# A change to a kernel

A Trainium2 kernel in raw Bass. Each change is traced through the code before it is run; then its result is given, and at the end why.

## The inputs

From the reference program:

~~~python
kernel_name = 'mk_gps_d2_gnn_r8_6b84e8'
~~~

The reference program's inputs, by name, type and shape:

~~~text
x: float32 [1250, 768]
src: int32 [20000]
dst: int32 [20000]
L0_gnn_W: float32 [64, 64]
L0_gnn_attn_l: float32 [1, 12, 64]
L0_gnn_attn_r: float32 [1, 12, 64]
L0_gnn_W_res: float32 [64, 64]
L0_mix_w_qkv: float32 [768, 2304]
L0_mix_w_proj: float32 [768, 768]
L0_mix_b_proj: float32 [768]
L0_ffn_router_w: float32 [8, 768]
L0_ffn_router_b: float32 [8]
L0_ffn_expert_w: float32 [8, 768, 768]
L0_ffn_expert_b: float32 [8, 768]
L1_gnn_W1: float32 [768, 768]
L1_gnn_b1: float32 [768]
L1_gnn_W2: float32 [768, 768]
L1_gnn_b2: float32 [768]
L1_mix_w_qkv: float32 [768, 2304]
L1_mix_w_proj: float32 [768, 768]
L1_mix_b_proj: float32 [768]
L1_ffn_Wg: float32 [8, 768]
L1_ffn_bg: float32 [8]
L1_ffn_W1: float32 [8, 768, 384]
L1_ffn_b1: float32 [8, 384]
L1_ffn_W2: float32 [8, 384, 768]
L1_ffn_b2: float32 [8, 768]
~~~

## The kernel

This version passes the check below. Parts that the changes do not touch are left out, as marked.

~~~python
import concourse.bass as bass
from concourse import mybir
F32 = mybir.dt.float32
FR = mybir.dt.float32r
BF16 = mybir.dt.bfloat16
F16 = mybir.dt.float16
I32 = mybir.dt.int32
U32 = mybir.dt.uint32
ALU = mybir.AluOpType
ACT = mybir.ActivationFunctionType
AX = mybir.AxisListType
P = 128
N = 1250
NT, T = 10, 125
C = 768
KC = C // P
# ... lines 17 to 23 left out
NE = 8
# ... lines 25 to 44 left out
DEN_AT = {3: (1, 3), 7: (5, 7), 9: (9,)}
RSLOTS = 3
DCH = [(0, 4), (4, 4), (8, 2)]
# ... lines 48 to 54 stand in the diff
class Jobs:
    def __init__(self):
        self.owner, self.at = [], {}
    def add(self, name, owners):
        self.at[name] = len(self.owner)
        self.owner += owners
    def filled(self, m):
        return sum(o is not None for o in self.owner[:m + 1])
    def emptied(self, who, m):
        return sum(o == who for o in self.owner[:m + 1])
def plan_jobs():
# ... lines 66 to 90 left out
    for L in (1, 2, 3):
# ... lines 92 to 97 left out
        else:
# ... lines 99 to 107 left out
            j.add("v1", [v] * 18)
            j.add("dinv", [v] * 3)
            j.add("proj1", [v] * 20)
# ... lines 111 to 123 stand in the diff
    J = plan_jobs()
    cursor = [(nc.sbuf_base + 63) // 32 * 32]
    def sb(name, shape, dt=F32):
        n = 1
        for s in shape[1:]:
            n *= s
        n *= 2 if dt in (BF16, F16) else 4
        t = nc.alloc_sbuf_tensor_at(name, shape, dt, offset=cursor[0])
        cursor[0] += (n + 31) // 32 * 32
        return t[:]
    PS = nc.alloc_psum_tensor("PS", [P, 8, 512], F32)[:]
    X = sb("X", [T, NT, C])
    xt_base = cursor[0]
    XT = sb("XT", [P, KC, N])
    at_base = cursor[0]
    AT = sb("AT", [T, NT, N], FR)
    ident = sb("ident", [P, P])
# ... lines 141 to 155 left out
    before = sb("before", [T, T], BF16)
    onesb = sb("onesb", [T, T], BF16)
    runs = sb("runs", [T, NE, NT])
# ... lines 159 to 165 stand in the diff
    base = cursor[0]
    top = nc.sbuf_usable_end // 32 * 32
    cursor[0] = top - XNB * C * 4
    XN = sb("XN", [T, XNB, C])
    cursor[0] = top - XNB * C * 4
    ARW = sb("ARW", [AR, N])
    cursor[0] = top - XNB * C * 4
# ... lines 173 to 177 left out
    cursor[0] = top - XNB * C * 4 - 8192
# ... lines 179 to 189 left out
    cursor[0] = base
# ... lines 191 to 196 left out
    cursor[0] = small
    QT = sb("QT", [P, KC, N])
    cursor[0] = at_base
# ... lines 200 to 205 left out
    cursor[0] = base
    RBS1 = sb("RB_1", [T, 2, DMAX])
    cursor[0] = base
# ... lines 209 to 214 left out
    cursor[0] = rb_base = base + 5024 + 4 * 2 * DMAX * 4 + 2 * DMAX * 4 + 4 * P * 4 + 64
    RBS = [sb("RB_0", [T, 2, DMAX])]
# ... lines 217 to 222 stand in the diff
    assert cursor[0] <= ut_base + 4 * DMAX * 4
    OHS = [OHA[:, k] for k in range(SLOTS // 2)] + [OHB[:, k] for k in range(SLOTS // 2)]
    cursor[0] = top - XNB * C * 4 - 8192 - 3904
# ... lines 226 to 237 left out
    cursor[0] = base + 5024
# ... lines 239 to 243 left out
    cursor[0] = top - XNB * C * 4 - 8192
# ... lines 245 to 247 left out
    cursor[0] = small
# ... lines 249 to 253 left out
    EB4 = sb("EB4", [T, 4, NE])
    POS = sb("POS", [T, NT, 2])
# ... lines 256 to 261 stand in the diff
    DROW = sb("DROW", [1, N])
    TOK = sb("TOK", [P, ETC])
# ... lines 264 to 270 left out
    cursor[0] = xt_base
# ... lines 272 to 275 left out
    cursor[0] = at_base
# ... lines 277 to 281 left out
    cursor[0] = small
# ... lines 283 to 288 left out
    cursor[0] = yg_base
    BB1 = sb("BB1", [T, 2, C])
    assert cursor[0] <= top - XNB * C * 4
    cursor[0] = top - XNB * C * 4 - YB[3] * C * 4
# ... lines 293 to 295 left out
    cursor[0] = gt_base
# ... lines 297 to 302 left out
    cursor[0] = base + KC * C * 4
    HH = sb("HH", [T, 2, NT, C], FR)
    hf_base = cursor[0]
    assert hf_base >= yg_base + 2 * C * 4
# ... lines 307 to 312 stand in the diff
    assert cursor[0] <= top - XNB * C * 4
    cursor[0] = top - 5024
    DB = sb("DB", [P, N])
    sem = nc.alloc_semaphore
    x_in = [sem(f"x_in{g}") for g in range(len(XGROUPS))]
    e_in, gw_in, c_in = sem("e_in"), sem("gw_in"), sem("c_in")
    w_in = [sem("w_in0"), sem("w_in1")]
    consts = sem("consts")
    pe_filled, act_emptied, dve_emptied = sem("pe_filled"), sem("act_emptied"), sem("dve_emptied")
    ln_var, ln_std, xn_ready = sem("ln_var"), sem("ln_std"), sem("xn_ready")
    wide_ready, edge_f, ranged, table_ready = sem("wide_ready"), sem("edge_f"), sem("ranged"), sem("table_ready")
    oh_ready, oh_free, acc_done, arow_ready, tr_filled, tr_emptied = (sem(s) for s in (
        "oh_ready", "oh_free", "acc_done", "arow_ready", "tr_filled", "tr_emptied"))
    vz_ready, gmax_ready, arw_ready, r_exp, r_out, f_ready = (sem(s) for s in (
        "vz_ready", "gmax_ready", "arw_ready", "r_exp", "r_out", "f_ready"))
    wbd_ready, wbd_zero, iota_done = sem("wbd_ready"), sem("wbd_zero"), sem("iota_done")
    w_ready, w_left, acc_full, ut_ready, fin_pe, rdn_ready, n1_ready, fin_dve, pool_step = (sem(s) for s in (
        "w_ready", "w_left", "acc_full", "ut_ready", "fin_pe", "rdn_ready", "n1_ready", "fin_dve", "pool_step"))
    rb_in = [sem(f"rb_in{b}") for b in range(RSLOTS)]
    kexp, qexp, kvb_zero = sem("kexp"), sem("qexp"), sem("kvb_zero")
    gexp_in, gexp_out, gates_ready = sem("gexp_in"), sem("gexp_out"), sem("gates_ready")
    w_used, sum_step = sem("w_used"), sem("sum_step")
# ... lines 335 to 342 stand in the diff
    misc_in = sem("misc_in")
    y_cleared = sem("y_cleared")
    stage_done = sem("stage_done")
    xn_out = [sem(f"xn_out{b}") for b in range(XNB)]
    sel_ready, ranked, tab_ready, y_all = sem("sel_ready"), sem("ranked"), sem("tab_ready"), sem("y_all")
    eb_in = sem("eb_in")
    yg_in = {L: [sem(f"yg_in{L}{b}") for b in range(YB[L])] for L in (1, 3)}
    xg_in, turned_n, xgt_ready, y_filled, y_free, ys_out, yg_used, hid_filled, hid_summed, hid_ready, ht_filled, \
        ht_ready = ({L: [sem(f"{n}{L}{b}") for b in range(2)] for L in (1, 3)} for n in (
# ... lines 352 to 357 left out
    def bank(m):
        return PS[:, m % 8, :]
# ... lines 360 to 382 left out
    last = lambda name, n: J.at[name] + n - 1
# ... lines 384 to 387 left out
    def _(sp):
# ... lines 389 to 408 left out
        def unit_left(u):
            sp.wait_ge(pe_filled, J.filled(used[u]))
# ... lines 411 to 433 left out
        for n, (w, b) in enumerate(((rwT, rb), (fgT, fbg))):
            sp.dma_start(RWS[:, n], w.rearrange("(k p) e -> p k e", p=P)).then_inc(small_in, 16)
            sp.dma_start(RBI[:, n], b.partition_broadcast(T)).then_inc(small_in, 16)
# ... lines 437 to 449 left out
        sp.wait_ge(fin_dve, len(UNITS))
# ... lines 451 to 454 left out
        sp.wait_ge(pe_filled, J.filled(J.at["q1a_0"]))
# ... lines 456 to 479 left out
    def _(pool):
        nc.gpsimd.memset(ident, 0.0).then_inc(pool_step, 1)
        pool.wait_ge(pool_step, 1)
        nc.gpsimd.affine_select(out=ident, in_=ident, compare_op=ALU.not_equal, fill=1.0, base=0,
# ... lines 484 to 491 left out
        pool.wait_ge(pe_filled, J.filled(J.at[f"proj0_{NT - 1}"] + 1))
        nc.gpsimd.iota(iota_i, pattern=[[1, N]], base=0, channel_multiplier=0).then_inc(consts, 1)
        pool.wait_ge(w_ready, 2 * NT * len(UNITS))
        for t in range(NT):
            d = AT[:, t, t * T:(t + 1) * T]
            nc.gpsimd.tensor_tensor(d, d.bitcast(F32), ident[0:T, 0:T], ALU.add).then_inc(loops, 1)
# ... lines 498 to 538 left out
    def _(pe):
        def begin(m):
            for k in range(m - 8, -1, -1):
                if k % 8 == m % 8 and J.owner[k]:
                    pe.wait_ge(act_emptied if J.owner[k] == "act" else dve_emptied, J.emptied(J.owner[k], k))
                    break
            return bank(m)
        def transpose_tile(L, t, m):
            pe.wait_ge(xn_ready, L * NT + t + 1)
            for b in range(2):
                ps = begin(m + b)
                for k in range(3):
                    last = nc.tensor.transpose(ps[:, k * T:(k + 1) * T],
                                               XN[:, t % XNB, (3 * b + k) * P:(3 * b + k + 1) * P], ident[0:T, 0:T])
                last.then_inc(pe_filled, 1)
# ... lines 554 to 556 left out
        def rows(m0, lhsT, w, t, halves=2, last_inc=None):
            for b in range(halves):
                ps = begin(m0 + b)
# ... lines 560 to 562 left out
                last.then_inc(pe_filled, 1)
        def columns(m0, w, rhs):
            for q in range(KC):
                for c, (o, n) in enumerate(CH):
                    ps = begin(m0 + 3 * q + c)
# ... lines 568 to 570 left out
                    last.then_inc(pe_filled, 1)
        pe.wait_ge(consts, 1)
        transpose_tile(0, 0, J.at["lnt0_0"])
        for t in range(NT):
            if t + 1 < NT:
                transpose_tile(0, t + 1, J.at[f"lnt0_{t + 1}"])
            pe.wait_ge(act_emptied, J.emptied("act", J.at[f"lnt0_{t}"] + 1))
            m = J.at[f"kv{t}"]
            rows(m, XT, weights(0), t)
            rows(m + 2, XT, weights(1), t)
            if t == 0:
                pe.wait_ge(edge_f, 1)
                ps = begin(J.at["edges"])
                for k in range(4):
                    last = nc.tensor.transpose(ps[0:T, k * 80:(k + 1) * 80], EF[:, k, :], ident[0:80, 0:80])
                last.then_inc(pe_filled, 1)
            if t == 1:
                pe.wait_ge(ranged, 1)
                ps = begin(J.at["spans"])
                for k in range(2):
                    last = nc.tensor.transpose(ps[0:2 * NT, k * 80:(k + 1) * 80],
                                               hit[:, k, :, :].rearrange("p a b -> p (a b)"), ident[0:80, 0:80])
                last.then_inc(pe_filled, 1)
            if t == 2:
                pe.wait_ge(ranged, 2)
                ps = begin(J.at["rng"])
                nc.tensor.transpose(ps[0:1, 0:2 * NT], rng, ident[0:2 * NT, 0:2 * NT]).then_inc(pe_filled, 1)
                pe.wait_ge(gw_in, 48)
                ps = begin(J.at["attn_vec"])
                nc.tensor.matmul(ps[:, 0:2 * H], wide, attn_sb, start=True, stop=True).then_inc(pe_filled, 1)
        pe.wait_ge(vz_ready, 1)
        for b in range(2):
            ps = begin(J.at["att_rows"] + b)
            for k in range(KC):
                for c in range(2):
                    o, n = RCH[2 * b + c]
                    last = nc.tensor.matmul(ps[c * D:c * D + AR, 0:n], vz[:, k, :], XT[:, k, o:o + n], start=(k == 0),
                                            stop=(k == KC - 1), tile_position=(0, c * D))
            last.then_inc(pe_filled, 1)
        pe.wait_ge(dve_emptied, J.emptied("dve", J.at["kvsum"] - 1))
        pe.wait_ge(act_emptied, J.emptied("act", J.at["kvsum"] - 1))
        for p in range(NP):
            ps = begin(J.at["kvsum"] + p)
            for t in range(NT):
                for h in range(2):
                    o = p * P + h * D
                    last = nc.tensor.matmul(ps[h * D:(h + 1) * D, 0:D + 1], KR[:, t, o:o + D], VR[:, t, p, h, :],
                                            start=(t == 0), stop=(t == NT - 1), tile_position=(0, h * D))
            last.then_inc(pe_filled, 1)
        pe.wait_ge(gmax_ready, 1)
        ps = begin(J.at["att_max"])
        nc.tensor.matmul(ps[:, 0:1], sel44, gmax[:, 4:5], start=True, stop=True).then_inc(pe_filled, 1)
        w = weights(2)
        for q in range(KC):
            for c, (o, n) in enumerate(CH):
                ps = begin(J.at[f"q0_{q}"] + c)
                for k in range(KC):
                    last = nc.tensor.matmul(ps[:, 0:n], w[:, k, q * P:(q + 1) * P], XT[:, k, o:o + n],
                                            start=(k == 0), stop=(k == KC - 1))
                last.then_inc(pe_filled, 1)
            if q == 1:
                pe.wait_ge(arw_ready, 1)
                ps = begin(J.at["att_cols"])
                for k in range(NT):
                    last = nc.tensor.transpose(ps[0:T, k * H:(k + 1) * H], ARW[0:H, k * T:(k + 1) * T], ident[0:H, 0:H])
                last.then_inc(pe_filled, 1)
        pe.wait_ge(dve_emptied, J.emptied("dve", J.at[f"q0_{KC - 1}"] + 2))
        def linear(t):
            for b in range(2):
                ps = begin(J.at[f"lin{t}"] + b)
# ... lines 641 to 643 left out
                last.then_inc(pe_filled, 1)
        def turned_rows(t):
            for b in range(2):
                ps = begin(J.at[f"lint{t}"] + b)
                pe.wait_ge(lo_ready, 2 * t + b + 1)
                for k in range(3):
                    last = nc.tensor.transpose(ps[:, k * T:(k + 1) * T], LO[:, t % 3, (3 * b + k) * P:(3 * b + k + 1) * P],
                                               ident[0:T, 0:T])
                last.then_inc(pe_filled, 1)
        def projected(t):
            pe.wait_ge(act_emptied, J.emptied("act", J.at[f"lint{t}"] + 1))
# ... lines 655 to 668 left out
        pe.wait_ge(act_emptied, J.emptied("act", m))
        pe.wait_ge(dve_emptied, J.emptied("dve", m))
        pe.wait_ge(wbd_ready, 64)
        def turn_round(r):
# ... lines 673 to 675 left out
            ps = PS[0:T, 6 + r % 2, :]
            if kind == "ft":
                for k in range(3):
                    last = nc.tensor.matmul(ps[:, k * P:(k + 1) * P], XT[:, 3 * q + k, g * T:(g + 1) * T], WBD[:, 0:P],
                                            start=True, stop=True)
            else:
                if q == 0:
                    pe.wait_ge(arow_ready, 3 * (g + 1))
                for k in range(4 * q, min(4 * q + 4, NT)):
                    last = nc.tensor.transpose(ps[:, (k % 4) * T:(k % 4 + 1) * T], AROW[:, g % 2, k * T:(k + 1) * T],
                                               ident[0:T, 0:T])
            last.then_inc(tr_filled, 1)
        round_of = {key: r for r, key in enumerate(TRR)}
        for g in range(NT):
            n = nc.tensor.value_load(table[0:1, 1, g:g + 1], min_val=2, max_val=TURNS)
            done_before = nc.tensor.value_load(table[0:1, 2, g:g + 1], min_val=0, max_val=TURNS * NT)
            def counted(u, first):
                for k in range(SLOTS):
                    pe.wait_ge(oh_ready, u * (2 * SLOTS) + 2 * k + 2)
                    for c, (o, w) in enumerate(CH):
                        last = nc.tensor.matmul(PS[0:T, 3 * (g % 2) + c, 0:w], OHD[:, k, :], OHS[k][:, o:o + w],
# ... lines 697 to 705 left out
            nc.tensor.matmul(PS[0:T, 3 * (g % 2) + 2, 0:16], zeros[:, 0:T], zeros[:, 0:16], start=False, stop=True,
# ... lines 707 to 714 left out
        def turned_unit(u):
            c, p = UNITS[u]
            t0, nt = DCH[c]
            if u:
                pe.wait_ge(fin_dve, u)
            for i in range(nt):
                t = t0 + i
                nc.tensor.matmul(PS[0:T, 6, i * P:(i + 1) * P], XT[:, p, t * T:(t + 1) * T], WBD[:, P:], start=True, stop=True)
            pe.wait_ge(ut_ready, 2 * u + 2)
            for i in range(nt):
                nc.tensor.matmul(PS[0:T, 5, 2 * i:2 * i + 2], UT[:, u % 2, 1, i * T:(i + 1) * T], pick, start=True, stop=True)
            for i in range(nt):
                last = nc.tensor.transpose(PS[0:T, 4, i * P:(i + 1) * P], UT[:, u % 2, 0, i * T:(i + 1) * T], ident)
            last.then_inc(fin_pe, 1)
        pe.wait_ge(small_in, 64)
# ... lines 730 to 737 stand in the diff
            for k in range(3):
# ... lines 739 to 753 stand in the diff
                k = u * NT + s
                num, den = PS[:, 2 * (u % 2), 0:n], PS[:, 2 * (u % 2) + 1, 0:n]
# ... lines 756 to 758 left out
                for j in range(2):
                    last = nc.tensor.matmul(num[j * D:(j + 1) * D], F[:, s, 2 * p + j, 0:D], WR[k % WSLOTS][:, j, 0:n],
                                            start=(s == 0), stop=(s == NT - 1), tile_position=(0, j * D))
# ... lines 762 to 765 left out
                for s1 in DEN_AT.get(s, ()):
                    for q in range(4):
                        s2, j = s1 - 1 + q // 2, q % 2
                        last = nc.tensor.matmul(den[32 * q:32 * (q + 1)], F[:, s2, 2 * p + j, DW - 32:DW],
                                                WR[(u * NT + s2) % WSLOTS][:, j, 0:n], start=(s1 == 1), stop=(s1 == NT - 1),
                                                tile_position=(0, 32 * q))
                    last.then_inc(acc_full if s1 == NT - 1 else w_left, 1)
                if s == 3 and u:
                    turned_unit(u - 1)
                if u in LN1_IN:
                    t = LN1_IN[u]
# ... lines 777 to 787 stand in the diff
        def route(L):
            k = 1 if L == 1 else 2
            pe.wait_ge(sel_ready, k)
            ps = begin(J.at[f"rank{L}"])
# ... lines 792 to 794 left out
            nc.tensor.matmul(ps[0:T, n:n + NE], onesb, SUMS[:, :, NT - 1], start=True, stop=True).then_inc(pe_filled, 1)
            ps = begin(J.at[f"tokens{L}"])
# ... lines 797 to 801 left out
            last.then_inc(pe_filled, 1)
            m = J.at[f"tokens{L}"]
            pe.wait_ge(act_emptied, J.emptied("act", m))
            pe.wait_ge(dve_emptied, J.emptied("dve", m))
        def turn(L, n, a, wait_in, copied=None):
# ... lines 807 to 815 left out
            for k in range(KC):
                last = nc.tensor.transpose(PS[:, b0 + k // 3, (k % 3) * P:(k % 3 + 1) * P], XG[:, a, k * P:(k + 1) * P], ident)
# ... lines 818 to 828 left out
        def expert0(n, a, free=None):
# ... lines 830 to 832 left out
            for b in range(2):
                for k in range(KC):
                    last = nc.tensor.matmul(PS[:, 4 + 2 * a + b, 0:HC], XGT[:, a, k, :],
# ... lines 836 to 853 left out
        for c, (o, n) in enumerate(CH):
            ps = begin(J.at["deg_rows"] + c)
            for t in range(NT):
                last = nc.tensor.matmul(ps[:, 0:n], onesr[0:T, :], AT[:, t, o:o + n], start=(t == 0), stop=(t == NT - 1))
            last.then_inc(pe_filled, 1)
        ps = begin(J.at["deg_cols"])
# ... lines 860 to 862 left out
        last.then_inc(pe_filled, 1)
# ... lines 864 to 866 left out
        for c, (o, n) in enumerate(QC):
            pe.wait_ge(act_emptied, J.emptied("act", J.at[f"lnt2_{2 * c + 1}"] + 1))
            for q in range(KC):
# ... lines 870 to 872 left out
                ps = begin(J.at[f"q1a_{c}"] + q if q < 3 else J.at[f"q1b_{c}"] + q - 3)
                for k in range(KC):
                    last = nc.tensor.matmul(ps[:, 0:n], w[:, k, q * P:(q + 1) * P], XT[:, k, o:o + n],
                                            start=(k == 0), stop=(k == KC - 1))
                last.then_inc(pe_filled, 1)
        for n, name in ((1, "k1"), (2, "v1")):
            columns(J.at[name], weights(U_MIX1 + n), XT)
        pe.wait_ge(dg_ready, 1)
        for q in range(3):
            ps = begin(J.at["dinv"] + q)
            for t in range(4 * q, min(4 * q + 4, NT)):
                last = nc.tensor.matmul(ps[:, (t % 4) * T:(t % 4 + 1) * T], ones[0:T, :], DG[:, t, :], start=True, stop=True)
            last.then_inc(pe_filled, 1)
        w = weights(U_MIX1 + 3)
        pe.wait_ge(dve_emptied, J.emptied("dve", J.at["v1"] + 17))
# ... lines 888 to 890 left out
        for t in range(NT):
            rows(J.at["conv1"] + 2 * t, XT, w, t)
        pe.wait_ge(hf_hi, 20)
        pe.wait_ge(hf_used, 20)
        for q in range(KC):
            for c, (o, n) in enumerate(CH):
                ps = begin(J.at["agg1"] + 3 * q + c)
# ... lines 898 to 901 left out
                last.then_inc(pe_filled, 1)
        w = weights(U_GCN + 1)
        pe.wait_ge(h1_ready, 18)
# ... lines 905 to 911 stand in the diff
                    for s in range(NT):
                        for v in range(2):
                            last = nc.tensor.matmul(ps[0:T, 0:HC], AT[:, s, t * T:(t + 1) * T],
                                                    HH[:, v, s, b * HC:(b + 1) * HC],
                                                    start=(s + v == 0), stop=(s == NT - 1 and v == 1))
# ... lines 917 to 926 stand in the diff
        over3 = nc.tensor.value_load(TAB[0:1, 2, 1:2], min_val=1, max_val=2)
        FC = FH // P
        def hidden(n, a, copied=None, free=None):
# ... lines 930 to 933 left out
            for k in range(KC):
                last = nc.tensor.matmul(PS[:, 2 + a, 0:FH], XGT[:, a, k, :],
# ... lines 936 to 938 left out
        def turn_hidden(n, a):
            pe.wait_ge(hid_ready[3], n + 1)
            pe.wait_ge(ht_ready[3], n + 1)
            for k in range(FC):
                last = nc.tensor.transpose(PS[:, 4, k * P:(k + 1) * P], HR[:, a, k * P:(k + 1) * P], ident)
            last.then_inc(ht_filled[3], 1)
        def expert1(n, a):
# ... lines 946 to 949 left out
            for b in range(2):
                for k in range(FC):
                    o = KC * FH + k * C + b * HC
                    last = nc.tensor.matmul(PS[:, 5 + b, 0:HC], HT[:, k, :],
# ... lines 954 to 975 left out
    def _(act):
        def full(m):
            act.wait_ge(pe_filled, J.filled(m))
            return bank(m)
# ... lines 980 to 982 left out
        def turned_tile(L, t):
            for b in range(2):
                ps = full(J.at[f"lnt{L}_{t}"] + b)
                nc.scalar.activation(XT[:, 3 * b:3 * b + 3, t * T:(t + 1) * T],
                                     ps[:, 0:3 * T].rearrange("p (k n) -> p k n", k=3), ACT.Copy).then_inc(act_emptied, 1)
# ... lines 988 to 995 left out
        for t in range(NT):
# ... lines 997 to 1000 left out
            for b in range(2):
                n = 2 * t + b
                ps = full(J.at[f"kv{t}"] + b)
                if n >= 2:
                    act.wait_ge(dve_emptied, J.emptied("dve", J.at[f"kv{t - 1}"] + b))
                lower_exp(TK[:, n % 2, :], ps[0:T, 0:HC], kexp)
            for b in range(2):
                ps = full(J.at[f"kv{t}"] + 2 + b)
                nc.scalar.activation(VR[:, t, 3 * b:3 * b + 3, :, 0:D].rearrange("p k r n -> p (k r) n"),
                                     ps[0:T, 0:HC].rearrange("p (k n) -> p k n", k=6), ACT.Copy).then_inc(act_emptied, 1)
        for r in range(18):
            n = CH[r % 3][1]
            if r == 6:
                ps = full(J.at["att_cols"])[0:T, 0:NT * H]
                nc.scalar.activation(U.rearrange("p t h -> p (t h)"), ps, ACT.Exp, scale=1.0 - SLOPE)
                nc.scalar.activation(P2.rearrange("p t h -> p (t h)"), ps, ACT.Exp, scale=SLOPE)
                nc.scalar.drain().then_inc(act_emptied, 1)
# ... lines 1018 to 1022 left out
            ps = full(J.at[f"q0_{r // 3}"] + r % 3)
            if r >= 4:
                act.wait_ge(dve_emptied, J.emptied("dve", J.at[f"q0_{(r - 4) // 3}"] + (r - 4) % 3))
            else:
                act.wait_ge(pe_filled, J.filled(J.at["kvsum"] + 5))
            lower_exp(TQ[:, r % 4 // 2, r % 2, 0:n], ps[:, 0:n], qexp)
        for t in range(NT):
            for b in range(2):
                ps = full(J.at[f"lint{t}"] + b)
                nc.scalar.activation(QT[:, 3 * b:3 * b + 3, t * T:(t + 1) * T],
                                     ps[:, 0:3 * T].rearrange("p (k n) -> p k n", k=3), ACT.Copy).then_inc(act_emptied, 1)
        def empty_round(r):
            kind, g, q = TRR[r]
            act.wait_ge(tr_filled, r + 1)
            ps = PS[0:T, 6 + r % 2, :]
            if kind == "ft":
                for k in range(6):
                    h = 6 * q + k
                    nc.scalar.activation(F[:, g, h, 0:D], ps[:, k * D:(k + 1) * D], ACT.Copy, scale=P2[:, g, h:h + 1])
                nc.scalar.drain().then_inc(tr_emptied, 1)
            else:
                w = min(4 * q + 4, NT) - 4 * q
                nc.scalar.activation(AT[:, 4 * q:4 * q + w, g * T:(g + 1) * T],
                                     ps[:, 0:w * T].rearrange("p (s n) -> p s n", s=w), ACT.Copy).then_inc(tr_emptied, 1)
        round_of = {key: r for r, key in enumerate(TRR)}
        act.wait_ge(iota_done, 1)
        nc.scalar.activation(F[:, :, :, D:D + 1], P2.unsqueeze(3), ACT.Copy).then_inc(f_ready, 1)
        for g in range(NT):
# ... lines 1051 to 1055 left out
            for c, (o, n) in enumerate(CH):
                nc.scalar.activation(AROW[:, g % 2, o:o + n], PS[0:T, 3 * (g % 2) + c, 0:n], ACT.Copy).then_inc(arow_ready, 1)
# ... lines 1058 to 1066 left out
            act.dma_start(xn_d[t * T + PA:(t + 1) * T, :], XN[PA:T, b, :]).then_inc(xn_out[b], 16)
        def empty_half(t, b):
            act.wait_ge(tn_filled, 2 * t + b + 1)
# ... lines 1070 to 1075 stand in the diff
                act.wait_ge(acc_full, 2 * u + j + 1)
                if u >= 2 and j == 0:
                    act.wait_ge(fin_pe, u - 1)
                nc.scalar.activation(UT[:, u % 2, j, 0:nt * T], PS[:, 2 * (u % 2) + j, 0:nt * T],
# ... lines 1080 to 1085 stand in the diff
            for j in range(2):
                for i in range(nt):
                    nc.scalar.activation(N1[:, i, j * D:(j + 1) * D], PS[0:T, 4, i * P + j * D:i * P + (j + 1) * D], ACT.Copy,
                                         scale=RDN[:, i, j:j + 1])
            nc.scalar.drain().then_inc(n1_ready, 1)
            if u + 1 in LN1_IN:
                keep_rows(1, LN1_IN[u + 1])
                for b in range(2):
                    empty_half(LN1_IN[u + 1], b)
        for t in range(LATE, NT):
            root(1, t)
        for t in range(LATE, NT):
# ... lines 1098 to 1103 stand in the diff
            act.wait_ge(gates_ready, k)
            nc.scalar.activation(TV[:, :, 1, :], OT, ACT.Copy, scale=pcol[0:T, :]).then_inc(tv_ready, 1)
        def columns_of(L, n, a, turned=None, used=None):
# ... lines 1107 to 1110 left out
            for b in range(2):
                nc.scalar.activation(XGT[:, a, 3 * b:3 * b + 3, :], PS[:, b0 + b, 0:3 * P].rearrange("p (k n) -> p k n", k=3),
                                     ACT.Copy)
# ... lines 1114 to 1136 left out
        def q1_column(c, q):
            o, n = QC[c]
            ps = full(J.at[f"q1a_{c}"] + q if q < 3 else J.at[f"q1b_{c}"] + q - 3)
            nc.scalar.activation(QK[:, q, o:o + n], ps[:, 0:n], ACT.Copy, accum_out=SQQ[:, 0, q, c:c + 1])
            nc.scalar.activation(JK[:, q % 2, 0:n], ps[:, 0:n], ACT.Square, accum_out=SQQ[:, 1, q, c:c + 1])
            nc.scalar.drain().then_inc(act_emptied, 1)
        for c, (o, n) in enumerate(CH):
            ps = full(J.at["deg_rows"] + c)
            nc.scalar.activation(DROW[:, o:o + n], ps[0:1, 0:n], ACT.Copy).then_inc(deg_sum, 1)
            nc.scalar.drain().then_inc(act_emptied, 1)
        ps = full(J.at["deg_cols"])
        nc.scalar.activation(DT, ps[0:T, 0:2 * NT:2], ACT.Sqrt).then_inc(deg_root, 1)
        nc.scalar.drain().then_inc(act_emptied, 1)
# ... lines 1150 to 1163 left out
        for r in range(18):
            q, c = r // 3, r % 3
            o, n = CH[c]
            ps = full(J.at["k1"] + r)
# ... lines 1168 to 1170 left out
            nc.scalar.activation(JK[:, r % 2, 0:n], ps[:, 0:n], ACT.Copy, accum_out=SQK[:, 0, q, c:c + 1])
            nc.scalar.drain().then_inc(act_emptied, 1)
        act.wait_ge(norm_in, 1)
        nc.scalar.activation(SC[:, 0:2], S4[:, 2:4], ACT.Sqrt).then_inc(norm_out, 1)
        def scaled_rows(name, k):
            for r in range(20):
                t, b = r // 2, r % 2
                ps = full(J.at[name] + r)
                if 20 * k + r >= 2:
                    act.wait_ge(hf_used, 20 * k + r - 1)
                nc.scalar.activation(HF[:, b, :], ps[0:T, 0:HC], ACT.Copy, scale=DT[:, t:t + 1]).then_inc(act_emptied, 1)
                nc.scalar.drain()
                nc.scalar.activation(HH[:, 0, t, b * HC:(b + 1) * HC], HF[:, b, :], ACT.Copy).then_inc(hf_hi, 1)
        scaled_rows("conv1", 0)
        act.wait_ge(misc_in, 16)
        for r in range(18):
            q, c = r // 3, r % 3
            o, n = CH[c]
            act.wait_ge(dve_emptied, J.emptied("dve", J.at["agg1"] + r))
            nc.scalar.activation(XT[:, q, o:o + n], TA[:, r % 2, 0:n], ACT.Relu, bias=B1C[:, q:q + 1]).then_inc(h1_ready, 1)
        scaled_rows("conv2", 1)
        root(3, 0)
        for t in range(NT + 1):
            if t + 1 < NT:
                root(3, t + 1)
# ... lines 1196 to 1201 stand in the diff
        over3 = nc.scalar.value_load(TAB[0:1, 2, 1:2], min_val=1, max_val=2)
        nc.scalar.drain().then_inc(y_free[3], 1)
# ... lines 1204 to 1210 left out
        def hidden_columns(n):
            act.wait_ge(ht_filled[3], n + 2)
            act.wait_ge(y_filled[3], n + 1)
            nc.scalar.activation(HT, PS[:, 4, 0:FH].rearrange("p (k n) -> p k n", k=FH // P), ACT.Copy).then_inc(ht_ready[3], 1)
# ... lines 1215 to 1231 left out
    def _(dve):
        def full(m):
            dve.wait_ge(pe_filled, J.filled(m))
# ... lines 1235 to 1240 stand in the diff
        dve.wait_ge(consts, 8)
        V.tensor_copy(pref, pref_i)
# ... lines 1243 to 1254 left out
        V.memset(runs[:, :, 0:1], 0.0)
        for n in range(2):
# ... lines 1257 to 1262 stand in the diff
        V.memset(KVB, 0.0)
        def half_stats(t, b):
# ... lines 1265 to 1272 left out
        def normal(L, t):
# ... lines 1274 to 1276 left out
            if t >= XNB:
                if L == 1:
                    dve.wait_ge(tn_filled, 2 * (t - XNB) + 2)
                else:
                    dve.wait_ge(pe_filled, J.filled(J.at[f"lnt{L}_{t - XNB}"] + 1))
# ... lines 1282 to 1294 left out
        for t in range(NT):
# ... lines 1296 to 1302 left out
            if t == 1:
                ps = full(J.at["edges"])
# ... lines 1305 to 1326 left out
            if t == 2:
                ps = full(J.at["spans"])
# ... lines 1329 to 1331 left out
            if t == 3:
                ps = full(J.at["rng"])
# ... lines 1334 to 1357 left out
                ps = full(J.at["attn_vec"])
# ... lines 1359 to 1368 left out
            for b in range(2):
                n = 2 * t + b
                ps = full(J.at[f"kv{t}"] + b)
# ... lines 1372 to 1374 left out
        for b in range(2):
            ps = full(J.at["att_rows"] + b)
# ... lines 1377 to 1383 left out
        for p in range(NP):
            ps = full(J.at["kvsum"] + p)
# ... lines 1386 to 1390 left out
        ps = full(J.at["att_max"])
# ... lines 1392 to 1396 left out
        for r in range(18):
# ... lines 1398 to 1401 left out
            ps = full(J.at[f"q0_{r // 3}"] + r % 3)
# ... lines 1403 to 1406 left out
        def normal_rows(t):
            for b in range(2):
                ps = full(J.at[f"lin{t}"] + b)[0:T, 0:3 * (P + 2)].rearrange("p (k n) -> p k n", k=3)
# ... lines 1410 to 1412 left out
                if b == 0 and t >= 3:
                    dve.wait_ge(pe_filled, J.filled(J.at[f"lint{t - 3}"] + 1))
# ... lines 1415 to 1418 left out
        def add_tile(name, t):
            for b in range(2):
                ps = full(J.at[name] + b)
                xs = X[:, t, b * HC:(b + 1) * HC]
                V.tensor_tensor(xs, ps[0:T, 0:HC], xs, ALU.add).then_inc(dve_emptied, 1)
        def add_rows(name, n=20):
            for r in range(n):
                t, b = r // 2, r % 2
                ps = full(J.at[name] + r)
# ... lines 1428 to 1460 left out
        def denominators(u):
# ... lines 1462 to 1464 left out
            V.tensor_scalar(rdn, PS[0:T, 5, 0:2 * nt], TINY, None, ALU.max)
# ... lines 1466 to 1468 left out
        def add_unit(u):
# ... lines 1470 to 1473 left out
            V.tensor_tensor(z, z, PS[0:T, 6, 0:nt * P].rearrange("p (t c) -> p t c", t=nt), ALU.add)
            V.drain()
            xs = X[:, t0:t0 + nt, p * P:(p + 1) * P]
            V.scalar_tensor_tensor(out=xs, in0=z, scalar=0.0, in1=xs, op0=ALU.max, op1=ALU.add).then_inc(fin_dve, 1)
# ... lines 1478 to 1484 stand in the diff
            dve.wait_ge(rb_in[u % RSLOTS], 16 * (u // RSLOTS + 1))
            for s in range(NT):
# ... lines 1487 to 1498 left out
                if u in LN1_IN and s == 1:
                    V.drain()
                    spread_of(1, LN1_IN[u])
                if u in LN1_IN and s == 3:
                    normal(1, LN1_IN[u])
                if u == len(UNITS) - 1 and s == 1:
                    for t in range(LATE, NT):
# ... lines 1506 to 1512 stand in the diff
        denominators(len(UNITS) - 1)
        add_unit(len(UNITS) - 1)
        V.drain()
        for t in range(LATE, NT):
            half_stats(t, 1)
        V.drain()
        for t in range(LATE, NT):
            V.bn_aggr(mv[:, t, :], stats[:, t, :])
        V.drain()
        for t in range(LATE, NT):
            V.tensor_scalar(std[:, t:t + 1], mv[:, t, 1:2], LN_EPS, None, ALU.add).then_inc(ln_var, 1)
        for t in range(LATE, NT):
            normal(1, t)
        for t in range(LATE, NT):
            bias_logits(t)
        V.drain().then_inc(stage_done, 1)
        def route(L, k, normalised):
# ... lines 1530 to 1538 left out
            left = LG
            for n in range(2):
# ... lines 1541 to 1545 left out
                if n == 0:
                    left = g(7)
                    step(V.scalar_tensor_tensor(out=left, in0=picks[:, 0], scalar=LOWEST, in1=LG, op0=ALU.mult, op1=ALU.add))
# ... lines 1549 to 1552 left out
            V.tensor_tensor(g(0), LG, spread(r(0)), ALU.subtract)
            V.drain().then_inc(gexp_in, 1)
            ps = full(J.at[f"rank{L}"])
# ... lines 1556 to 1578 left out
            ps = full(J.at[f"tokens{L}"])
# ... lines 1580 to 1608 left out
        def expert_rows(L, n, a, i):
# ... lines 1610 to 1613 left out
            V.tensor_tensor(YS[:, a, :].rearrange("p (b c) -> p b c", b=2), PS[:, b0:b0 + 2, 0:HC],
# ... lines 1615 to 1646 left out
        for t in range(NT):
            V.tensor_scalar(DG[:, t, :], ident[0:T, 0:T], DT[:, t:t + 1], None, ALU.mult)
        V.drain().then_inc(dg_ready, 1)
        for r in range(18):
            q, c = r // 3, r % 3
            o, n = CH[c]
            dve.wait_ge(act_emptied, J.emptied("act", J.at["k1"] + r))
# ... lines 1654 to 1662 left out
        V.scalar_tensor_tensor(out=SC[:, 4], in0=SC[:, 2], scalar=float(N), in1=SC[:, 3], op0=ALU.mult, op1=ALU.add)
# ... lines 1664 to 1668 left out
        for r in range(18):
            q, c = r // 3, r % 3
            o, n = CH[c]
            ps = full(J.at["v1"] + r)
            V.scalar_tensor_tensor(out=QK[:, q, o:o + n], in0=ps[:, 0:n], scalar=SC[:, 5, q:q + 1], in1=QK[:, q, o:o + n],
                                   op0=ALU.mult, op1=ALU.mult).then_inc(dve_emptied, 1)
        for q in range(3):
            ps = full(J.at["dinv"] + q)
# ... lines 1677 to 1692 left out
        for r in range(18):
            o, n = CH[r % 3]
            ps = full(J.at["agg1"] + r)
# ... lines 1696 to 1699 left out
        for t in range(NT + 1):
            if t < NT:
                for b in range(2):
                    ps = full(J.at[f"agg2_{t}"] + b)
# ... lines 1704 to 1707 left out
                if t == NT - 1:
                    V.drain().then_inc(stage_done, 1)
# ... lines 1710 to 1716 stand in the diff
        route(3, 2, False)
        dve.wait_ge(eb_in, 48)
        turns3 = nc.vector.value_load(TAB[0:1, 2, 0:1], min_val=1, max_val=ET_MAX // 2 - 1)
        over3 = nc.vector.value_load(TAB[0:1, 2, 1:2], min_val=1, max_val=2)
        def hidden_bias(n, a, turned=None):
# ... lines 1722 to 1725 left out
            V.tensor_tensor(HR[:, a, :], PS[:, 2 + a, 0:FH], BH[:, bass.ds(e, 1), :].rearrange("p a b -> p (a b)"),
# ... lines 1727 to 1773 left out
~~~

## The check

Each version is built for the chip and then run in the instruction-level simulator with its race detector on. The run must end, and the outputs must be finite and agree with the reference within bounds. A version can fail by a data race, a semaphore race, a deadlock, NaN or inf, wrong values, a read of memory that it has not written, or a refusal by the build. The simulator fills memory that was never written with NaN and refuses most reads of bytes that still belong to an earlier tile.

## Change 1, to the kernel above

~~~diff
--- before.py
+++ after.py
@@ -48,7 +48,9 @@
 UNITS = [(c, p) for c in range(len(DCH)) for p in range(NP)]
 LATE = DCH[-1][0]
 LN1_IN = {(c + 1) * NP + 1 + i: DCH[c][0] + i for c in range(len(DCH) - 1) for i in range(DCH[c][1])}
-LG_AT = 384
+LR_AT = 384
+LG_AT = 64
+RG = 4
 DMAX = 4 * T
 QC = [(o, 250) for o in range(0, N, 250)]
 YB = {1: 4, 3: 7}
@@ -111,13 +113,15 @@
             j.add("conv1", [a] * 20)
             j.add("agg1", [v] * 18)
             j.add("conv2", [a] * 20)
-            for t in range(NT + 3):
+            for t in range(NT + 4):
                 if t < NT:
                     j.add(f"agg2_{t}", [v] * 2)
                 if 2 <= t < NT + 2:
                     j.add(f"lnt3_{t - 2}", [a] * 2)
-                if t >= 3:
-                    j.add(f"lg3_{t - 3}", [v])
+                if 3 <= t < NT + 3:
+                    j.add(f"lr3_{t - 3}", [a])
+                if t >= 4:
+                    j.add(f"lg3_{t - 4}", [v])
     return j
 def graph_transformer(nc, xn_d, y_d, x, src, dst, gW, gWT, gWresT, attnT, w0, wp0, bp0, rwT, rb, ewT, eb,
                       W1, b1c, W2, b2, w1, wp1, bp1, fgT, fbg, fW1, fb1, fW2, fb2, out):
@@ -159,7 +163,9 @@
     tqk = sb("tqk", [T, KT])
     IDXA = sb("IDXA", [T, KT], U32)
     GW = sb("GW", [T, 2, NT])
-    RWS = sb("RWS", [P, 2, KC, NE])
+    RWA = sb("RWA", [P, 2 * KC * NE + P // RG - NE])
+    RWS = RWA[:, 0:2 * KC * NE].rearrange("p (n k e) -> p n k e", n=2, k=KC)
+    fold = sb("fold", [P, NE])
     RBI = sb("RBI", [T, 2, NE])
     LG = sb("LG", [T, NT, NE])
     DT = sb("DT", [T, NT])
@@ -217,6 +223,7 @@
     F = sb("F", [T, NT, H, DW])
     ut_base = cursor[0]
     UT = sb("UT", [P, 2, 2, DMAX])
+    LR = {1: sb("LR1", [P, 2, T])}
     assert cursor[0] <= top - XNB * C * 4 - 8192 - 4096, cursor[0]
     cursor[0] = ut_base
     OHB = sb("OHB", [T, SLOTS // 2, N], BF16)
@@ -256,6 +263,9 @@
     TB = sb("TB", [T, 2, KT])
     TL = sb("TL", [T, KT])
     OHR = sb("OHR", [T, KT, P], BF16)
+    ot_base = cursor[0]
+    LR[2] = sb("LR2", [P, 2, T])
+    cursor[0] = ot_base
     OT = sb("OT", [T, KT, ETC])
     TV = sb("TV", [T, KT, 2, ETC], BF16)
     TOKF = sb("TOKF", [P, ETC])
@@ -307,6 +317,7 @@
     HF = sb("HF", [T, 2, HC])
     TA = sb("TA", [P, 2, 418])
     B1C = sb("B1C", [P, KC])
+    LR[3] = sb("LR3", [P, 2, T])
     assert cursor[0] <= top - 5024, cursor[0]
     cursor[0] = hf_base
     DG = sb("DG", [T, NT, T])
@@ -335,8 +346,8 @@
     k2_ready, k2_used, deg_sum, deg_root, hf_hi, hf_used, h1_ready, loops = (sem(s) for s in (
         "k2_ready", "k2_used", "deg_sum", "deg_root", "hf_hi", "hf_used", "h1_ready", "loops"))
     lo_ready = sem("lo_ready")
-    tn_filled, tn_emptied, lg_filled, lg_emptied, dg_ready = (sem(s) for s in (
-        "tn_filled", "tn_emptied", "lg_filled", "lg_emptied", "dg_ready"))
+    tn_filled, tn_emptied, lr_filled, lr_emptied, lg_filled, lg_emptied, dg_ready = (sem(s) for s in (
+        "tn_filled", "tn_emptied", "lr_filled", "lr_emptied", "lg_filled", "lg_emptied", "dg_ready"))
     norm_in, norm_out = sem("norm_in"), sem("norm_out")
     tok_ready, tv_ready = sem("tok_ready"), sem("tv_ready")
     mix_bias, small_in, done, stored = sem("mix_bias"), sem("small_in"), sem("done"), sem("stored")
@@ -730,8 +741,6 @@
         def turned_half(t, b):
             if b == 0:
                 pe.wait_ge(xn_ready, LN_AT[1] + t + 1)
-                if 0 < t < LATE:
-                    pe.wait_ge(lg_emptied, t)
             elif t < LATE:
                 pe.wait_ge(tn_emptied, 2 * t + 1)
             ps = PS[:, 7 if t < LATE else 2 * (t - LATE) + b, :]
@@ -739,15 +748,23 @@
                 last = nc.tensor.transpose(ps[:, k * T:(k + 1) * T],
                                            XN[:, t % XNB, (3 * b + k) * P:(3 * b + k + 1) * P], ident[0:T, 0:T])
             last.then_inc(tn_filled, 1)
-        def logits(n, ps, t):
+        def logit_rows(n, ps, t):
             for k in range(KC):
-                last = nc.tensor.matmul(ps, XT[:, k, t * T:(t + 1) * T], RWS[:, n, k, :], start=(k == 0), stop=(k == KC - 1))
+                g = k % RG
+                last = nc.tensor.matmul(ps[g * (P // RG):(g + 1) * (P // RG), :], RWA[:, (n * KC + k) * NE:(n * KC + k) * NE + P // RG],
+                                        XT[:, k, t * T:(t + 1) * T], start=(k < RG), stop=(k + RG >= KC),
+                                        tile_position=(0, g * (P // RG)))
             return last
+        def logit_rows1(t):
+            pe.wait_ge(tn_emptied, 2 * t + 2)
+            if 0 < t <= LATE:
+                pe.wait_ge(lr_emptied, t)
+            ps = PS[:, 6, 0:T] if t > LATE else PS[:, 7, LR_AT:LR_AT + T]
+            logit_rows(0, ps, t).then_inc(lr_filled, 1)
         def logits1(t):
-            pe.wait_ge(tn_emptied, 2 * t + 2)
-            if t:
-                pe.wait_ge(lg_emptied, t)
-            logits(0, PS[0:T, 7, LG_AT + t * NE:LG_AT + (t + 1) * NE], t).then_inc(lg_filled, 1)
+            pe.wait_ge(lr_emptied, t + 1)
+            nc.tensor.matmul(PS[0:T, 5, LG_AT + t * NE:LG_AT + (t + 1) * NE], LR[1 if t < LATE else 2][:, t % 2, :], fold, start=True,
+                             stop=True).then_inc(lg_filled, 1)
         for u, (c, p) in enumerate(UNITS):
             n = DCH[c][1] * T
             for s in range(NT):
@@ -777,11 +794,15 @@
                     if s in (5, 7):
                         turned_half(t, (s - 5) // 2)
                     if s == 9:
-                        logits1(t)
+                        logit_rows1(t)
+                if u - 1 in LN1_IN and s == 1:
+                    logits1(LN1_IN[u - 1])
         turned_unit(len(UNITS) - 1)
         for t in range(LATE, NT):
             for b in range(2):
                 turned_half(t, b)
+        for t in range(LATE, NT):
+            logit_rows1(t)
         for t in range(LATE, NT):
             logits1(t)
         pe.wait_ge(lg_emptied, NT)
@@ -905,7 +926,7 @@
         for t in range(NT):
             rows(J.at["conv2"] + 2 * t, XT, w, t)
         pe.wait_ge(hf_used, 40)
-        for t in range(NT + 3):
+        for t in range(NT + 4):
             if t < NT:
                 for b in range(2):
                     ps = begin(J.at[f"agg2_{t}"] + b)
@@ -917,10 +938,14 @@
                     last.then_inc(pe_filled, 1)
             if 2 <= t < NT + 2:
                 transpose_tile(3, t - 2, J.at[f"lnt3_{t - 2}"])
-            if t >= 3:
+            if 3 <= t < NT + 3:
                 pe.wait_ge(act_emptied, J.emptied("act", J.at[f"lnt3_{t - 3}"] + 1))
-                ps = begin(J.at[f"lg3_{t - 3}"])
-                logits(1, ps[0:T, 0:NE], t - 3).then_inc(pe_filled, 1)
+                ps = begin(J.at[f"lr3_{t - 3}"])
+                logit_rows(1, ps[:, 0:T], t - 3).then_inc(pe_filled, 1)
+            if t >= 4:
+                pe.wait_ge(act_emptied, J.emptied("act", J.at[f"lr3_{t - 4}"]))
+                ps = begin(J.at[f"lg3_{t - 4}"])
+                nc.tensor.matmul(ps[0:T, 0:NE], LR[3][:, t % 2, :], fold, start=True, stop=True).then_inc(pe_filled, 1)
         route(3)
         pe.wait_ge(tab_ready, 2)
         turns3 = nc.tensor.value_load(TAB[0:1, 2, 0:1], min_val=1, max_val=ET_MAX // 2 - 1)
@@ -1070,6 +1095,10 @@
             ps = PS[:, 7 if t < LATE else 2 * (t - LATE) + b, :]
             nc.scalar.activation(XT[:, 3 * b:3 * b + 3, t * T:(t + 1) * T],
                                  ps[:, 0:3 * T].rearrange("p (k n) -> p k n", k=3), ACT.Copy).then_inc(tn_emptied, 1)
+        def empty_rows(t):
+            act.wait_ge(lr_filled, t + 1)
+            ps = PS[:, 6, 0:T] if t > LATE else PS[:, 7, LR_AT:LR_AT + T]
+            nc.scalar.activation(LR[1 if t < LATE else 2][:, t % 2, :], ps, ACT.Copy).then_inc(lr_emptied, 1)
         for u, (c, p) in enumerate(UNITS):
             nt = DCH[c][1]
             for j in range(2):
@@ -1080,6 +1109,11 @@
                                      ACT.Copy).then_inc(ut_ready, 1)
             if u + 1 in LN1_IN:
                 root(1, LN1_IN[u + 1])
+            if u in LN1_IN:
+                t = LN1_IN[u]
+                if t >= 2:
+                    act.wait_ge(lg_filled, t - 1)
+                empty_rows(t)
             act.wait_ge(rdn_ready, u + 1)
             if u:
                 act.wait_ge(fin_dve, u)
@@ -1098,6 +1132,9 @@
             keep_rows(1, t)
             for b in range(2):
                 empty_half(t, b)
+        for t in range(LATE, NT):
+            act.wait_ge(lg_filled, t - 1)
+            empty_rows(t)
         def route(k):
             act.wait_ge(gexp_in, k)
             nc.scalar.activation(RS[:, 1], RS[:, 0], ACT.Exp).then_inc(gexp_out, 1)
@@ -1196,6 +1233,9 @@
             if t:
                 keep_rows(3, t - 1)
                 turned_tile(3, t - 1)
+            for n in ([t - 2] if 2 <= t < NT else [NT - 2, NT - 1] if t == NT else []):
+                ps = full(J.at[f"lr3_{n}"])
+                nc.scalar.activation(LR[3][:, n % 2, :], ps[:, 0:T], ACT.Copy).then_inc(act_emptied, 1)
         route(2)
         act.wait_ge(tab_ready, 2)
         turns3 = nc.scalar.value_load(TAB[0:1, 2, 0:1], min_val=1, max_val=ET_MAX // 2 - 1)
@@ -1235,6 +1275,7 @@
             return bank(m)
         V = nc.vector
         V.memset(ones, 1.0)
+        V.memset(RWA, 0.0)
         V.memset(WBD, 0.0).then_inc(wbd_zero, 1)
         V.memset(vz, 0.0)
         V.memset(sel44, 0.0)
@@ -1257,6 +1298,9 @@
             V.tensor_copy(tqk[:, n:KT:2], tq)
         V.tensor_copy(onesr, ones)
         V.tensor_tensor(pick, ident[:, 31:64:32], ident[:, 95:128:32], ALU.add)
+        for g in range(RG):
+            o = g * (P // RG)
+            V.tensor_copy(fold[o:o + P // RG, :], ident[o:o + P // RG, o:o + NE])
         V.tensor_copy(sel44[:, 0:H], ident[0:H, 0:H])
         V.tensor_copy(sel44[:, 32:32 + H], ident[0:H, 0:H])
         V.memset(VR[:, :, :, :, D:], 1.0)
@@ -1478,7 +1522,7 @@
         dve.wait_ge(small_in, 64)
         def bias_logits(t):
             dve.wait_ge(lg_filled, t + 1)
-            V.tensor_tensor(LG[:, t, :], PS[0:T, 7, LG_AT + t * NE:LG_AT + (t + 1) * NE], RBI[:, 0, :],
+            V.tensor_tensor(LG[:, t, :], PS[0:T, 5, LG_AT + t * NE:LG_AT + (t + 1) * NE], RBI[:, 0, :],
                             ALU.add).then_inc(lg_emptied, 1)
         for u, (c, p) in enumerate(UNITS):
             t0, nt = DCH[c]
@@ -1506,7 +1550,7 @@
                         half_stats(t, 0)
                 if u and s == 6:
                     denominators(u - 1)
-                if u - 1 in LN1_IN and s == 4:
+                if u - 1 in LN1_IN and s == 8:
                     bias_logits(LN1_IN[u - 1])
                 if u and s == 9:
                     add_unit(u - 1)
@@ -1710,7 +1754,7 @@
                 spread_of(3, t)
             if t:
                 normal(3, t - 1)
-            for n in ([t - 3] if 3 <= t < NT else list(range(NT - 3, NT)) if t == NT else []):
+            for n in ([t - 4] if 4 <= t < NT else list(range(NT - 4, NT)) if t == NT else []):
                 ps = full(J.at[f"lg3_{n}"])
                 V.tensor_tensor(LG[:, n, :], ps[0:T, 0:NE], RBI[:, 1, :], ALU.add).then_inc(dve_emptied, 1)
         V.drain()
~~~

### Trace

1. The hunks, in order.
 - `LG_AT` goes 384→64; `LR_AT` = 384 and `RG` = 4 are new.
 - The job plan adds `lr3_*` (owner act) and moves `lg3_*` one trip later.
 - `RWS` becomes a view of `RWA` [128,120]; `fold` [128,8] is new.
 - `LR[1]` sits after `UT`, `LR[2]` under `OT`, `LR[3]` after `B1C`.
 - Semaphores `lr_filled` and `lr_emptied` are new.
 - PE: `turned_half` loses its `lg_emptied` wait; `logit_rows`, `logit_rows1` and a new `logits1` (bank 5) appear; the late loop and the LN3 loop are regrouped.
 - ACT: `empty_rows`, plus `lr3` evacuation.
 - DVE: `memset(RWA)`, the `fold` copies, `bias_logits` reading bank 5 at s == 8 instead of 4, and `lg3` at t-4.

2. Arithmetic of the fold. For k = 0..5, g = 0,1,2,3,0,1. `start=(k < RG)` holds for 0..3, and k = 4, 5 add onto quadrants 0 and 1. `stop` holds for k ≥ 2. The weight slice is 32 columns from (n*6+k)*8; the largest is 88+32 = 120, the width of `RWA`. Rows 32g+8..32g+31 hold products of other weights. `fold[o:o+32]` = `ident[o:o+32, o:o+8]` picks only rows o..o+7, so LRᵀ·fold sums the right partials. The four start flags touch different quadrants, and the Trainium skill (PSUM) states that groups in different quadrants of one bank are independent.

3. Is every byte of `RWA` written? Columns 0..95 come from the two DMAs and 96..119 from the memset, finite zeros. `pe.wait_ge(small_in, 64)` covers the DMAs. Whether SP's RWS load follows the memset depends on waits in the left-out SP lines, so that point stays open. `fold` reads `ident` below the printed `dve.wait_ge(consts, 8)`. The copies start at 0, 32, 64, 96 on both sides, so the quadrants match.

4. Placement. `OHB` is asserted to end within `ut_base + 4 * DMAX * 4` = 8000 bytes, the size of `UT`, so `LR1`, placed after it, does not meet `OHB`. The limits themselves are in left-out lines, and no total can be formed. What else may lie under `LR2` is not printed.

5. Bank 7 in the unit loop. For u = 7, t = 0: halves at s = 5 and 7, `logit_rows1(0)` at s = 9 into columns 384..508. Could `turned_half(1,0)` at u = 8, s = 5 write bank 7 while ACT reads the rows? At u = 8, s = 1 PE runs `logits1(0)`, whose `pe.wait_ge(lr_emptied, t + 1)` needs 1. PE passes s = 1 only after ACT has read. The last trip, u = 16, t = 7, is followed by u = 17, s = 1. The removed wait is replaced.

6. Bank 5 in the unit loop. `logits1(t)` at unit u, s = 1 must follow DVE's `denominators(u-2)`. ACT reaches `empty_rows(t)` in trip u-1, after trip u-2 passed `act.wait_ge(rdn_ready, u-1)`, so that read is over. Could `bias_logits(t-1)` at DVE unit u-1, s = 8 still be reading? The weights for s = 9 appear to be produced after it on DVE, which is strict FIFO, and PE's s = 9 matmul leads to `acc_full`, ACT's `empty_rows` and `lr_emptied`. The lines producing `WR` are left out, so this chain rests on DVE being the producer. On the other side, `bias_logits` follows `denominators(u-1)` at s = 6, and the next `pick` write waits `fin_dve`, incremented by `add_unit` at s = 9, after the bias. Ordered.

7. Deadlock in the loop? PE at unit u, s = 1 waits for ACT trip u-1, which first passes `root(1, LN1_IN[u])`. That root needs `spread_of` at DVE unit u, s = 1, right after the weight that PE's own s = 1 matmul consumes. DVE gets there without further PE work, so the circle does not close.

8. `LR1` slots. `empty_rows(2)` overwrites slot 0 after `lg_filled` ≥ 1, meaning `logits1(0)` has read it. For t = 7 the wait is 6, which covers t = 5.

9. The late tiles, t = 8 and 9. `logit_rows1(8)` uses bank 7 after `lr_emptied` ≥ 8. `logit_rows1(9)` uses bank 6, last read by DVE's `add_unit(17)`. PE has by then passed `turned_half(9,0)`, which waits for `xn_ready` from `normal(1, 9)`, after that read. That bank is safe.

10. Next, `logits1(8)` then `logits1(9)`, both in bank 5, partitions 0..124, columns 128..135 and 136..143. The old `logits1` carried `if t: pe.wait_ge(lg_emptied, t)`; the new one waits only `lr_emptied, t + 1`. DVE's `bias_logits(8)` starts when `lg_filled` reaches 9 and reads bank 5. Does anything hold PE's `logits1(9)` until that read ends? Its wait is `lr_emptied` ≥ 10, from ACT's `empty_rows(9)`. That waits `lr_filled` ≥ 10 and `lg_filled` ≥ t-1 = 8, the latter already met by tile 7. `lg_emptied` = 9 appears on neither path, and `pe.wait_ge(lg_emptied, NT)` comes after both matmuls. So a PE write and a DVE read of bank 5, same quadrants, are unordered. The Trainium skill (PSUM) says two engines on one bank × quadrant collide even at disjoint columns.

11. Timing of that pair: ACT empties tiles 8 and 9 back to back, so `lr_emptied` can reach 10 close to the moment `logits1(8)` finishes. The overlap is a natural schedule.

12. The LN3 loop. ACT's job order lnt3_1, lr3_0, lnt3_2, … lnt3_9, lr3_8, lr3_9 matches its code, with trip t = 10 doing 8 and 9. DVE ends with lg3_6..9. `LR3` slot n%2 is rewritten after `full(lr3_n)`, which counts lg3_{n-2} before it. Six jobs a trip leave `begin` waiting on earlier trips only.

13. Weighing. Wrong values and deadlock find no support. The open points (the SP wait, the space, `LR2`) rest on unseen lines. The missing order between `logits1(9)` and `bias_logits(8)` on bank 5 follows from printed lines, so the forecast is a PSUM bank conflict reported as a data race.

Verdict before the run: it fails with a data race (chance of passing: 17 in 100).

### Result

The version failed with a data race.

~~~text
PsumBankConflict: PSUM bank conflict (core 0): PE WRITE(PS) and the earlier DVE READ(PS) both use PSUM bank 5, partitions 0-31, and nothing orders them: the earlier instruction is DVE instruction #1148 and engine PE is only synchronized with DVE instructions through #1147.
Prior Instruction I-12366 : DVE TensorTensor wait:S[lg_filled]>=9 out=[dt.float32@LG_76_set+64:[[80, 125], [1, 8]]] in=[dt.float32@PS_set+2688:[[4096, 125], [1, 8]], dt.float32@RBI_75_set:[[16, 125], [1, 8]]] op=AluOpType.add  update:S[lg_emptied]++1
Current Instruction I-4512 :  PE Matmult wait:S[lr_emptied]>=10 out=[dt.float32@PS_set+2696:[[4096, 125], [1, 8]]] in=[dt.float32@fold_74_set:[[8, 128], [1, 8]], dt.float32@LR2_143_set+125:[[250, 128], [1, 125]]] start_tensor_calc=True stop_tensor_calc=True tile_size=(128, 128) tile_position=(0, 0)  update:S[lg_filled]++1
~~~

## Trying a fix

Step 10 found this fault: PE instruction I-4512 is `logits1(9)`, held only by `lr_emptied` ≥ 10, and DVE instruction I-12366 is `bias_logits(8)`, started at `lg_filled` ≥ 9. Restoring the dropped `lg_emptied` wait for every t after the first orders bank 5.

~~~diff
--- before.py
+++ after.py
@@ -764,4 +764,6 @@
         def logits1(t):
             pe.wait_ge(lr_emptied, t + 1)
+            if t:
+                pe.wait_ge(lg_emptied, t)
             nc.tensor.matmul(PS[0:T, 5, LG_AT + t * NE:LG_AT + (t + 1) * NE], LR[1 if t < LATE else 2][:, t % 2, :], fold, start=True,
                              stop=True).then_inc(lg_filled, 1)
~~~

For t = 9 PE now waits until `bias_logits(8)` has raised `lg_emptied` to 9. That read needs only `logits1(8)`, so no circle forms. In the unit loop `bias_logits(t - 1)` stands at s == 8 of an earlier unit than `logits1(t)`, so the counts are reachable. The remaining risk is a fault that this one hid: the bytes under `LR2`, or the LN3 loop and `LR3`. The printed order there holds, so a pass is likelier. Chance of passing: 80 in 100.

The patched version failed with a data race.

~~~text
RaceCondition: Single-core race (core 0)
WRITE(LR3_176) without proper synchronization with prior op READ(XN_78) that updates xn_out0 to 144, but this WRITE only waited on xn_out0 >= 128. The prior op is SDMA packets on HWDGE queue of Activation (qActDynamicHW) engines 0,1,2,3,4,5,6,7,8,9,10,11,12,13,14,15 (#47 on engine 0).
Prior Instruction I-9336 : ACT DMACopy wait:S[xn_ready]>=31 out=[dt.float32@xn_rows_set:[[768, 112], [1, 768]]] in=[dt.float32@XN_78_set:[[2304, 112], [1, 768]]] queue=qActDynamicHW mode=Copy oob_is_err=True cce_op=AluOpType.bypass single_packet=False ant_dge_precooked=True  update:S[xn_out0]+=16
Current Instruction I-9363 : ACT Activation wait:S[pe_filled]>=343 out=[dt.float32@LR3_176_set+125:[[250, 128], [1, 125]]] in=[dt.float32@PS_set+3072:[[4096, 128], [1, 125]], 0, 1, 0] func=ActivationFunctionType.Copy  update:S[act_emptied]++1
~~~

### A second try, on top of the first

The run shows that the bank 5 fault is gone; another one that it hid now shows. ACT instruction I-9363 writes slot 1 of `LR3` (+125). The earlier DMA I-9336 still reads `XN` for tile 0 of LN3: `xn_ready` ≥ 31 is the first tile after three norms of 10, and its `xn_out0` must reach 144 where the write waited for 128. The bytes overlap: `HF`, `TA` and `B1C` take 3072 + 3360 + 32 bytes, so `LR3` starts at `hf_base` + 6464. The assert below it allows `top - 5024`, although `XN` starts at `top - XNB * C * 4`. The change's `LR[3]` line set this off. A wait would not do, for both are live through LN3. At `hf_base`, `LR3` lies inside the span asserted for `DG`, below `XN`, over `HF`.

~~~diff
--- before.py
+++ after.py
@@ -318,9 +318,10 @@
     TA = sb("TA", [P, 2, 418])
     B1C = sb("B1C", [P, KC])
-    LR[3] = sb("LR3", [P, 2, T])
     assert cursor[0] <= top - 5024, cursor[0]
     cursor[0] = hf_base
     DG = sb("DG", [T, NT, T])
     assert cursor[0] <= top - XNB * C * 4
+    cursor[0] = hf_base
+    LR[3] = sb("LR3", [P, 2, T])
     cursor[0] = top - 5024
     DB = sb("DB", [P, N])
~~~

`LR3` needs 1000 bytes where `DG` has 5000, so it ends below `XN`. `HF` is finished by then: PE waits `hf_used` ≥ 40 before `agg2`, and ACT writes `LR3` only after `pe_filled` counts `lr3_0`. `DG` was read before `conv1`. The risk is a left-out load or buffer for the last stage on these bytes, started once `HF` is free. As nothing live through `conv2` can lie there, a pass is likelier. Chance of passing: 77 in 100.

The patched version passed the check.

The first run bears out the bank 5 cause, and the second the overlap of `LR3` with `XN`; the values of `hf_base`, `top` and `XNB` are not printed, so that overlap is known from the message. The last one confirms both cures together; the patched version was not run on a chip. Only t = 9 was shown to need the restored wait, and it gives up the overlap of `logits1(9)` with `bias_logits(8)`. For the other t it likely repeats order that stood already. Moving `LR3` removes a real overlap of live bytes. That no left-out load lands on them while `LR3` is in use rests on this run.

## Why change 1 failed

Before the change, `if t: pe.wait_ge(lg_emptied, t)` in `logits1` kept the matmul of each tile behind the `bias_logits` read of the tile before it. The rule, from the Trainium skill's PSUM page, is that bank and 32-partition quadrant decide a conflict, not the columns.

A run on a chip could go wrong: that page reports error 1004 and wrong reads for a TensorE write overlapping a VectorE read, disjoint columns included.

The second fault has another rule: buffers placed by hand on the same bytes must not be live together, so a limit that suits buffers finished before LN3 does not suit one used during it.

The trace in hindsight. The forecast was right about the first fault. Step 10 decided it, and its counts and columns agree with the message.

The second fault lay in the placement. Step 4 weighed `LR1` and `LR2` and did not take up `LR3` beside `XN`, although the sizes and the assert are printed. Its sentence that the limits are in left-out lines is wrong as written: the asserts after `LR1` and `LR3` are printed, and only values in them are left out. They show that an overlap with `XN` was allowed, not that it took place. Step 12 looked at the slots and job order of `LR3`, not at its bytes.

Steps 3 and 4 left the SP wait and the space open; step 6 took DVE to produce `WR`, in left-out lines. Step 11 is a guess at timing. The runs accepted the build and gave no report on the doubts of steps 5 to 7. The failing version stopped before the LN3 loop, which the patched version ran to its end.

To carry over. When a PSUM result gains an intermediate stage on another engine and its old wait is swapped for that stage's semaphore, check whether the final reader still holds back the next write into the same bank and quadrant, in the tail loop as well as the steady loop. When that stage also needs a new buffer, compare its bytes with everything live while it is used, and not only with the assert that stands beside it.
